# A change to a kernel

A Trainium2 kernel in Tile. Each change is traced through the code before it is run; then its result is given, and at the end why.

## The inputs

The reference program's inputs, by name, type and shape:

~~~text
x: float32 [4, 512, 512]
ctx_512: float32 [4, 512, 128]
g_xattn: float32 [2]
g_ffn: float32 [2]
L0_xattn_Wq: float32 [128, 128]
L0_xattn_Wk: float32 [128, 128]
L0_xattn_gamma_raw: float32 []
L0_ffn_w_gate: float32 [2048, 512]
L0_ffn_w_up: float32 [2048, 512]
L0_ffn_w_down: float32 [512, 2048]
L1_xattn_Wq: float32 [2048, 512]
L1_xattn_w_kc_q: float32 [16, 128, 384]
L1_xattn_w_kc_kv: float32 [16, 128, 128]
L1_xattn_W_qr: float32 [16, 384, 64]
L1_xattn_W_kr: float32 [16, 128, 64]
L1_xattn_Wo: float32 [512, 2048]
L1_ffn_w_norm: float32 [512]
L1_ffn_w_gv: float32 [4096, 512]
L1_ffn_w_out: float32 [512, 2048]
~~~

## The kernel

This version passes the check below.

~~~python
import math
from contextlib import ExitStack
import concourse.bass as bass
import concourse.tile as tile
from concourse import mybir
from concourse.masks import make_identity
from concourse._compat import with_exitstack
F32 = mybir.dt.float32
BF = mybir.dt.bfloat16
AF = mybir.ActivationFunctionType
ALU = mybir.AluOpType
AX = mybir.AxisListType
P = 128
B, S, D = 4, 512, 512
NT = S // P
NC = D // P
FF = 2048
NF = FF // P
DC = 128
NH = 16
DQ = 384
TOPK = max(1, int(S * 0.3))
SIM_SCALE = 1.0 / (math.sqrt(32.0) * 4.0)
EPS = 1e-5
MAGIC = 12582912.0
GONE = -3.0e38
F8 = mybir.dt.float8e4
@with_exitstack
def flamingo_kernel(
    ctx: ExitStack,
    tc: tile.TileContext,
    x, cx, cxT, g_x, g_f, gamma_raw,
    wq0T, wk0T, gateT, upT, downT,
    wqh, wkcq, wkckv, wqr, wkr, woT,
    w_norm, gvT, outT,
    had, cosq, sinq, cosk, sink,
    out,
):
    nc = tc.nc
    const = ctx.enter_context(tc.tile_pool(name="const", bufs=1))
    small = ctx.enter_context(tc.tile_pool(name="small", bufs=4))
    xp = ctx.enter_context(tc.tile_pool(name="xp", bufs=8))
    dram = ctx.enter_context(tc.tile_pool(name="dram", bufs=1, space=bass.MemoryType.DRAM))
    bp = ctx.enter_context(tc.tile_pool(name="bg", bufs=1))
    hp = ctx.enter_context(tc.tile_pool(name="heads", bufs=2))
    wp = ctx.enter_context(tc.tile_pool(name="attn", bufs=2))
    ps = ctx.enter_context(tc.tile_pool(name="ps", bufs=4, space=bass.MemoryType.PSUM))
    pst = ctx.enter_context(tc.tile_pool(name="pst", bufs=2, space=bass.MemoryType.PSUM))
    psb = ctx.enter_context(tc.tile_pool(name="psb", bufs=2, space=bass.MemoryType.PSUM))
    def mm_ps(name):
        return ps.tile([P, 512], F32, tag="mm", name=name)
    def tr_ps(name):
        return pst.tile([P, 4, P], F32, tag="tr", name=name)
    alone = [True]
    turn_of = {"tr": 0, "big": 0, "front": 0}
    def mine(kind, every):
        turn_of[kind] += 1
        return not alone[0] or turn_of[kind] % every == 0
    def bg_ps(name):
        return psb.tile([P, 512], F32, tag="bg", name=name)
    def gate_ps(name):
        return mm_ps(name) if alone[0] else bg_ps(name)
    def bg_tr(name, dt=F32):
        if mine("tr", 4):
            return psb.tile([P, 4, P], dt, tag="bg", name=name)
        return pst.tile([P, 4, P], dt, tag="tr", name=name)
    def two_k(tag, bufs, name):
        return bp.tile([P, 512], F32, tag=tag, name=name, bufs=bufs)
    def front_t(name):
        if mine("front", 2):
            return two_k("front", 3, name)
        return wp.tile([P, 512], F32, tag="pp", name=name, bufs=7)
    def gate_t(name):
        if alone[0]:
            return wp.tile([P, 512], F32, tag="ro", name=name, bufs=7)
        return two_k("gate", 2, name)
    def back_t(name):
        return two_k("back", 2, name)
    def big(name):
        turn_of["big"] += 1
        if not alone[0] or turn_of["big"] % 5 in (1, 3, 0):
            return bp.tile([P, FF], F32, tag="big", name=name, bufs=3)
        t = wp.tile([P, NT, S], F32, tag="pT", name=name)
        return t.rearrange("p j s -> p (j s)")
    ident = const.tile([P, P], F32, tag="ident", name="ident")
    make_identity(nc, ident)
    identb = const.tile([P, P], BF, tag="identb", name="identb")
    nc.vector.tensor_copy(identb, ident)
    ones = const.tile([P, P], F32, tag="ones", name="ones")
    nc.vector.memset(ones, 1.0)
    magic = const.tile([P, 2], F32, tag="magic", name="magic")
    nc.vector.memset(magic[:, 0:1], MAGIC)
    nc.vector.memset(magic[:, 1:2], -MAGIC)
    had_sb = const.tile([P, P], F32, tag="had", name="had_sb")
    nc.scalar.dma_start(had_sb, had)
    wqk = const.tile([P, 2, DC], F32, tag="wqk", name="wqk")
    nc.scalar.dma_start(wqk[:, 0, :], wq0T)
    nc.scalar.dma_start(wqk[:, 1, :], wk0T)
    cos_q = const.tile([P, 3, S], F32, tag="cosq", name="cos_q")
    sin_q = const.tile([P, 3, S], F32, tag="sinq", name="sin_q")
    gx_raw = const.tile([P, 5], F32, tag="graw", name="gx_raw")
    nc.scalar.dma_start(gx_raw[:, 0:2], g_x.partition_broadcast(P))
    nc.scalar.dma_start(gx_raw[:, 2:4], g_f.partition_broadcast(P))
    nc.scalar.dma_start(gx_raw[:, 4:5], gamma_raw.partition_broadcast(P))
    gt = const.tile([P, 4], F32, tag="gt", name="gt")
    nc.scalar.activation(gt, gx_raw[:, 0:4], AF.Tanh)
    tgx0, tgx1, tgf0, tgf1 = (gt[:, i : i + 1] for i in range(4))
    gam = const.tile([P, 1], F32, tag="gam", name="gam")
    nc.scalar.activation(gam, gx_raw[:, 4:5], AF.Sigmoid)
    c_keep = const.tile([P, 1], F32, tag="ck", name="c_keep")
    nc.vector.tensor_scalar(c_keep, gam, -1.0, 1.0, ALU.mult, ALU.add)
    nc.vector.tensor_tensor(c_keep, c_keep, tgx0, ALU.mult)
    c_new = const.tile([P, 1], F32, tag="cn", name="c_new")
    nc.vector.tensor_scalar(c_new, gam, 0.5, tgx0, ALU.mult, ALU.mult)
    def drain(gen):
        try:
            while True:
                next(gen)
        except StopIteration as e:
            return e.value
    def rsqrt_cols(v, n, name):
        w = small.tile([P, n], F32, tag="rs_w", name=f"w_{name}")
        r = small.tile([P, n], F32, tag="rs_r", name=f"r_{name}")
        t = small.tile([P, n], F32, tag="rs_t", name=f"t_{name}")
        nc.vector.tensor_scalar(w, v, EPS, None, ALU.add)
        nc.scalar.activation(t, w, AF.Sqrt)
        nc.vector.reciprocal(r, t)
        nc.vector.tensor_tensor(t, r, r, ALU.mult)
        nc.vector.tensor_tensor(t, t, w, ALU.mult)
        nc.vector.tensor_scalar(t, t, -0.5, 1.5, ALU.mult, ALU.add)
        nc.vector.tensor_tensor(r, r, t, ALU.mult)
        return r
    def ln_stats(tiles, name):
        k = len(tiles)
        st = small.tile([P, k, 6], F32, tag=f"ln_st{k}", name=f"st_{name}")
        mv = small.tile([P, k, 2], F32, tag=f"ln_mv{k}", name=f"mv_{name}")
        for j, t in enumerate(tiles):
            nc.vector.bn_stats(st[:, j, :], t)
            nc.vector.bn_aggr(mv[:, j, :], st[:, j, :])
        return mv, rsqrt_cols(mv[:, :, 1], k, name)
    def ln_tile(dst, src, j, mv, r):
        nc.vector.tensor_scalar(
            dst, src, mv[:, j, 0:1], r[:, j : j + 1], ALU.subtract, ALU.mult
        )
    def scales(amax, mul, name):
        m = small.tile([P, 1], F32, tag="as_m", name=f"m_{name}")
        nc.vector.tensor_scalar(m, amax, mul, EPS, ALU.mult, ALU.max)
        sc = small.tile([P, 1], F32, tag="as_s", name=f"s_{name}")
        nc.vector.reciprocal(sc, m)
        nc.vector.tensor_scalar(sc, sc, 127.0, mul, ALU.mult, ALU.mult)
        return m, sc
    def turned(src, dst, n, name):
        for k in range(n):
            pt = bg_tr(f"ptq_{name}_{k}", BF)
            for c in range(4):
                nc.tensor.transpose(pt[:, c, :], src[:, (4 * k + c) * P : (4 * k + c + 1) * P], identb)
            nc.scalar.copy(dst[:, 4 * k : 4 * k + 4, :], pt)
    def unmagic(dst, src):
        if alone[0]:
            nc.scalar.activation(dst, src, AF.Identity, bias=magic[:, 1:2])
        else:
            nc.vector.tensor_scalar(dst, src, MAGIC, None, ALU.subtract)
    marks = {}
    def ternary(specs, names, hold):
        found = []
        def piece(src, inner, i, name):
            t = big(f"{name}{i}")
            marks["load"] = nc.sync.dma_start(
                t if inner == 1 else t.rearrange("p (c o) -> p c o", c=inner), src(i)
            )
            return t
        for (src, inner, n, dst, count), name in zip(specs, names):
            acc = small.tile([P, n], F32, tag=f"wacc{n}", name=f"acc_{name}")
            held = []
            for i in range(n):
                t = piece(src, inner, i, f"sa_{name}")
                held.append(t)
                junk = bp.tile([P, FF], BF, tag="q", name=f"ja_{name}{i}") if hold else t
                nc.scalar.activation(junk, t, AF.Abs, accum_out=acc[:, i : i + 1])
                yield 4.0
            tot = small.tile([P, 1], F32, tag="wtot", name=f"tot_{name}")
            nc.vector.tensor_reduce(tot, acc, AX.X, ALU.add)
            pt = bg_ps(f"pt_{name}")
            marks["sum"] = nc.tensor.matmul(pt[:, 0:1], ones, tot, start=True, stop=True)
            sc = const.tile([P, 1], F32, tag=f"ws_{name}", name=f"ws_{name}")
            nc.vector.tensor_scalar(sc, pt[:, 0:1], 1.0 / count, EPS, ALU.mult, ALU.max)
            inv = const.tile([P, 1], F32, tag=f"wi_{name}", name=f"wi_{name}")
            nc.vector.reciprocal(inv, sc)
            found.append(sc)
            for i in range(n):
                t = held[i] if hold else piece(src, inner, i, f"sb_{name}")
                nc.scalar.activation(t, t, AF.Identity, scale=inv, bias=magic[:, 0:1])
                marks["sign"] = nc.scalar.activation(
                    dst(i), t, AF.Sign, bias=magic[:, 1:2], saturate=False
                )
                yield 4.0
        return found
    def feed_weights(first, name):
        wa = bp.tile([P, NC, 2 * FF], F8, tag="wa", name=f"wa_{name}")
        wd = bp.tile([P, NF, D], F8, tag="wd", name=f"wd_{name}")
        down = (downT if first else outT).rearrange("(t c p) o -> t p c o", p=P, c=4)
        last = (
            lambda i: down[i], 4, NF // 4,
            lambda i: wd[:, 4 * i : 4 * i + 4, :].rearrange("p c o -> p (c o)"), FF * D,
        )
        if first:
            rows = lambda w: (lambda i: w[i * P : (i + 1) * P, :])
            specs = [
                (rows(gateT), 1, NC, lambda i: wa[:, i, FF:], FF * D),
                (rows(upT), 1, NC, lambda i: wa[:, i, :FF], FF * D),
                last,
            ]
            sg, su, sd = yield from ternary(specs, [f"{name}g", f"{name}u", f"{name}d"], True)
        else:
            part = lambda i: slice((i % 2) * FF, (i % 2 + 1) * FF)
            specs = [
                (
                    lambda i: gvT[(i // 2) * P : (i // 2 + 1) * P, part(i)], 1, 2 * NC,
                    lambda i: wa[:, i // 2, part(i)], 2 * FF * D,
                ),
                last,
            ]
            sg, sd = yield from ternary(specs, [f"{name}v", f"{name}d"], False)
            su = sg
        gd = const.tile([P, 1], F32, tag=f"gd_{name}", name=f"gd_{name}")
        nc.vector.tensor_tensor(gd, sd, tgf0 if first else tgf1, ALU.mult)
        return wa, wd, sg, su, gd
    def woven(*gens):
        live = list(gens)
        while live:
            for gen in list(live):
                try:
                    yield next(gen)
                except StopIteration:
                    live.remove(gen)
    def gated(u, zq, wa, dg, y):
        for o in range(4):
            pg = gate_ps(f"pg_{u}_{o}")
            pu = gate_ps(f"pu_{u}_{o}")
            for pw, at in ((pg, FF + o * 512), (pu, o * 512)):
                for c in range(NC):
                    nc.tensor.matmul(
                        pw, zq[:, c, :], wa[:, c, at : at + 512],
                        start=(c == 0), stop=(c == NC - 1),
                    )
            sg = gate_t(f"sg_{u}_{o}")
            nc.scalar.activation(sg, pg, AF.Silu, scale=dg)
            nc.vector.tensor_tensor(y[:, o * 512 : (o + 1) * 512], sg, pu, ALU.mult)
            yield 0.9
    reached = []
    def tiles(name, ready, wa, back, spread):
        def gate(j):
            zq, dg, du = ready[j]
            y = big(f"ya_{name}_{j}")
            return gated(f"{name}_{j}", zq, wa, dg, y), back(j, y, du)
        def go(gen, parts):
            for _ in range(parts):
                next(gen, None)
        if not alone[0]:
            last = iter(())
            for j in range(NT):
                if j == 2:
                    reached.append(name)
                front, behind = gate(j)
                yield from woven(front, last)
                last = behind
            yield from last
            return
        front, cur = gate(0)
        drain(front)
        last = None
        for j in range(NT):
            front, after = gate(j + 1) if j + 1 < NT else (iter(()), None)
            for k in range(8 if spread else 4):
                if spread:
                    go(cur, 1)
                if k % 2 == 0 or not spread:
                    go(front, 1)
                yield 0.0
            if spread:
                if last:
                    go(last, 4)
                go(cur, 4)
            else:
                go(cur, 4)
            if last:
                drain(last)
            last, cur = cur, after
        drain(last)
        yield 0.0
    def projected(u, z, mul, wd, gd, last):
        parts = 4 if alone[0] and last else 1
        amax = small.tile([P, 1], F32, tag="amax", name=f"amaxh_{u}")
        width = FF // parts
        part = lambda t, k: t[:, k * width : (k + 1) * width]
        if parts > 1:
            am = small.tile([P, parts], F32, tag="amp", name=f"amp_{u}", bufs=1)
            for k in range(parts):
                nc.vector.tensor_reduce(
                    am[:, k : k + 1], part(z, k), AX.X, ALU.max, apply_absolute_value=True
                )
            nc.vector.tensor_reduce(amax, am, AX.X, ALU.max)
        else:
            nc.vector.tensor_reduce(amax, z, AX.X, ALU.max, apply_absolute_value=True)
        yield 2.3
        m, sc = scales(amax, mul, f"h{u}")
        q = bp.tile([P, FF], BF, tag="q", name=f"q_{u}")
        if parts == 1:
            nc.vector.tensor_scalar(z, z, sc, MAGIC, ALU.mult, ALU.add)
            yield 1.9
            unmagic(q, z)
            yield 1.3
        else:
            for k in range(parts):
                nc.vector.tensor_scalar(part(z, k), part(z, k), sc, MAGIC, ALU.mult, ALU.add)
                unmagic(part(q, k), part(z, k))
            yield 1.6
            yield 1.6
        zT = bp.tile([P, NF, P], BF, tag="zT", name=f"zT_{u}")
        turned(q, zT, 4, f"h{u}")
        col = small.tile([P, 1], F32, tag="cols", name=f"col_{u}")
        nc.vector.tensor_scalar(col, m, 1.0 / 127.0, gd, ALU.mult, ALU.mult)
        yield 0.4
        pd = bg_ps(f"pd_{u}")
        for c in range(NF):
            nc.tensor.matmul(
                pd, zT[:, c, :], wd[:, c, :], start=(c == 0), stop=(c == NF - 1)
            )
        return pd, col
    xs = {}
    FILL = 800
    def adjacency(b):
        cT = front_t(f"cT_{b}")
        nc.sync.dma_start(cT, cxT[:, b * S : (b + 1) * S])
        proj = []
        for i in range(2):
            pq = bg_ps(f"pq_{b}_{i}")
            nc.tensor.matmul(pq, wqk[:, i, :], cT, start=True, stop=True)
            t = bp.tile([P, S], F32, tag=f"qk{i}", name=f"qk{i}_{b}")
            nc.scalar.copy(t, pq)
            proj.append(t)
        qT, kT = proj
        if alone[0]:
            adj = hp.tile([P, NT, S], F32, tag="hT", name=f"adj_{b}", bufs=1)
        else:
            adj = big(f"adj_{b}").rearrange("p (j s) -> p j s", j=NT)
        rounds = (TOPK + 7) // 8
        at = (TOPK - 1) % 8
        for two in range(0, NT, 2):
            if two == (0 if alone[0] else NT - 2):
                for k in range(NT):
                    t = xp.tile([P, D], F32, tag="x", name=f"x{b}_{k}")
                    nc.sync.dma_start(t, x[(b * NT + k) * P : (b * NT + k + 1) * P, :])
                    xs[b, k] = t
            pair = range(two, two + 2)
            sims, works, m8 = {}, {}, {}
            for j in pair:
                i = f"{b}_{j}"
                psim = bg_ps(f"psim_{i}")
                nc.tensor.matmul(psim, qT[:, j * P : (j + 1) * P], kT, start=True, stop=True)
                sims[j] = gate_t(f"sim_{i}")
                nc.scalar.activation(sims[j], psim, AF.Copy, scale=SIM_SCALE)
                works[j] = back_t(f"work_{i}")
            cur = dict(sims)
            for r in range(rounds):
                with tc.high_priority(offset=-FILL):
                    for j in pair:
                        m8[j] = small.tile([P, 8], F32, tag="m8", name=f"m8_{b}_{j}_{r}")
                        nc.vector.max(m8[j], cur[j])
                yield 1.3
                with tc.high_priority(offset=-FILL):
                    if r < rounds - 1:
                        for j in pair:
                            nc.vector.match_replace(works[j], m8[j], cur[j], GONE)
                            cur[j] = works[j]
                yield 1.4
            for j in pair:
                sg = front_t(f"sig_{b}_{j}")
                nc.scalar.activation(sg, sims[j], AF.Sigmoid)
                nc.vector.scalar_tensor_tensor(
                    adj[:, j, :], sims[j], m8[j][:, at : at + 1], sg, ALU.is_ge, ALU.mult
                )
        mv, r = ln_stats([xs[b, j] for j in range(NT)], f"a{b}")
        kr = small.tile([P, NT], F32, tag="ckr", name=f"ckr_{b}")
        nc.vector.tensor_scalar(kr, r, c_keep, None, ALU.mult)
        km = small.tile([P, NT], F32, tag="ckm", name=f"ckm_{b}")
        nc.vector.scalar_tensor_tensor(km, mv[:, :, 0], -1.0, kr, ALU.mult, ALU.mult)
        nc.vector.tensor_scalar(kr, kr, 1.0, None, ALU.add)
        yield 5.0
        for j in range(NT):
            i = f"{b}_{j}"
            pt = gate_ps(f"padj_{i}").rearrange("p (k q) -> p k q", k=NT)
            for k in range(NT):
                nc.tensor.transpose(pt[:, k, :], adj[:, k, j * P : (j + 1) * P], ident)
            if alone[0]:
                nc.scalar.activation(
                    xs[b, j], xs[b, j], AF.Identity, bias=km[:, j : j + 1], scale=kr[:, j : j + 1]
                )
            else:
                nc.vector.tensor_scalar(
                    xs[b, j], xs[b, j], kr[:, j : j + 1], km[:, j : j + 1], ALU.mult, ALU.add
                )
            sym = front_t(f"sym_{i}")
            nc.vector.tensor_tensor(sym, adj[:, j, :], pt.rearrange("p k q -> p (k q)"), ALU.add)
            nc.vector.scalar_tensor_tensor(
                xs[b, j], sym, c_new, xs[b, j], ALU.mult, ALU.add
            )
            yield 2.0
    def butterfly(src, dst, pat, parts):
        s4 = src.rearrange(pat, t=2, **parts)
        d4 = dst.rearrange(pat, t=2, **parts)
        return (
            (d4[:, :, 0, :], s4[:, :, 0, :], s4[:, :, 1, :], ALU.add),
            (d4[:, :, 1, :], s4[:, :, 0, :], s4[:, :, 1, :], ALU.subtract),
        )
    def feed0(b, w):
        wa, wd, s_gate, s_up, gd = w
        quick = alone[0]
        if not quick:
            mv, r = ln_stats([xs[b, j] for j in range(NT)], f"f{b}")
            yield 4.5
        ready = []
        for j in range(NT):
            u = f"f{b}_{j}"
            n = front_t(f"n_{u}")
            h = front_t(f"h_{u}")
            if quick:
                mv, r = ln_stats([xs[b, j]], f"f{b}_{j}")
                ln_tile(n, xs[b, j], 0, mv, r)
            else:
                ln_tile(n, xs[b, j], j, mv, r)
            for src, dst, g in ((n, h, 2), (h, n, 1)):
                for args in butterfly(src, dst, "p (g t q) -> p g t q", {"g": g}):
                    (nc.vector if quick else nc.gpsimd).tensor_tensor(*args)
            pt = bg_tr(f"pn_{u}")
            for c in range(NC):
                nc.tensor.transpose(pt[:, c, :], n[:, c * P : (c + 1) * P], ident)
            hT_ = front_t(f"hT_{u}")
            nc.scalar.copy(hT_, pt.rearrange("p c q -> p (c q)"))
            pz = bg_ps(f"pza_{u}")
            for c in range(NC):
                cols = slice(c * P, (c + 1) * P)
                nc.tensor.matmul(pz[:, cols], hT_[:, cols], had_sb, start=True, stop=True)
            amax = small.tile([P, 1], F32, tag="amax", name=f"amaxa_{u}")
            nc.vector.tensor_reduce(amax, pz, AX.X, ALU.max, apply_absolute_value=True)
            yield 1.2
            m, sc = scales(amax, 1.0 / math.sqrt(D), f"a{u}")
            dg = small.tile([P, 1], F32, tag="dg", name=f"dg_{u}", bufs=6)
            nc.vector.tensor_scalar(dg, m, 1.0 / 127.0, s_gate, ALU.mult, ALU.mult)
            du = small.tile([P, 1], F32, tag="du", name=f"du_{u}", bufs=6)
            nc.vector.tensor_scalar(du, m, 1.0 / 127.0, s_up, ALU.mult, ALU.mult)
            nc.vector.tensor_scalar(h, pz, sc, MAGIC, ALU.mult, ALU.add)
            q = bp.tile([P, D], BF, tag="qa", name=f"qa_{u}")
            unmagic(q, h)
            zq = bp.tile([P, NC, P], BF, tag="zq", name=f"zq_{u}", bufs=4)
            turned(q, zq, 1, f"a{u}")
            ready.append((zq, dg, du))
            yield 2.0
        def back(j, ya, du):
            u = f"f{b}_{j}"
            yb = big(f"yb_{u}")
            for src, dst, g in ((ya, yb, 8), (yb, ya, 4), (ya, yb, 2), (yb, ya, 1)):
                for args in butterfly(src, dst, "p (g t q) -> p g t q", {"g": g}):
                    nc.vector.tensor_tensor(*args)
                    yield 1.3
            for k in range(4):
                pt = bg_tr(f"ph_{u}_{k}")
                for c in range(4):
                    at = (4 * k + c) * P
                    nc.tensor.transpose(pt[:, c, :], ya[:, at : at + P], ident)
                hT_ = back_t(f"yT_{u}_{k}")
                nc.scalar.copy(hT_, pt.rearrange("p c q -> p (c q)"))
                pz = bg_ps(f"pzh_{u}_{k}")
                for c in range(4):
                    cols = slice(c * P, (c + 1) * P)
                    nc.tensor.matmul(pz[:, cols], hT_[:, cols], had_sb, start=True, stop=True)
                nc.scalar.activation(
                    yb[:, k * 512 : (k + 1) * 512], pz, AF.Copy, scale=1.0 / math.sqrt(FF)
                )
                yield 0.3
            pd, col = yield from projected(u, yb, du, wd, gd, j == NT - 1)
            nc.vector.scalar_tensor_tensor(xs[b, j], pd, col, xs[b, j], ALU.mult, ALU.add)
            yield 0.8
        yield from tiles(f"f{b}", ready, wa, back, True)
    def feed1(b, w, wn):
        wa, wd, s_gv, _, gd = w
        xr = []
        for j in range(NT):
            if (b, j) in spilled:
                t = xp.tile([P, D], F32, tag="x", name=f"xr{b}_{j}")
                nc.sync.dma_start(t, spilled[b, j])
            else:
                t = xs[b, j]
            xr.append(t)
        mv, r = ln_stats(xr, f"g{b}")
        v = small.tile([P, NT], F32, tag="rms_v", name=f"rv_{b}")
        nc.vector.tensor_tensor(v, r, r, ALU.mult)
        nc.vector.tensor_tensor(v, v, mv[:, :, 1], ALU.mult)
        rr = rsqrt_cols(v, NT, f"rms{b}")
        quick = alone[0]
        if quick:
            cols = small.tile([P, 4, NT], F32, tag="g_cols", name=f"gc_{b}", bufs=1)
            ca, cc, ka, kc = (cols[:, k, :] for k in range(4))
            nc.vector.tensor_tensor(ca, r, rr, ALU.mult)
            nc.vector.scalar_tensor_tensor(cc, mv[:, :, 0], -1.0, ca, ALU.mult, ALU.mult)
        yield 5.5
        ready = []
        for j in range(NT):
            u = f"g{b}_{j}"
            n = front_t(f"n_{u}")
            if quick:
                nc.scalar.activation(
                    n, xr[j], AF.Identity, bias=cc[:, j : j + 1], scale=ca[:, j : j + 1]
                )
                nc.vector.tensor_tensor(n, n, wn, ALU.mult)
            else:
                ln_tile(n, xr[j], j, mv, r)
                nc.vector.scalar_tensor_tensor(xr[j], n, tgf1, xr[j], ALU.mult, ALU.add)
                nc.vector.scalar_tensor_tensor(n, n, rr[:, j : j + 1], wn, ALU.mult, ALU.mult)
            amax = small.tile([P, 1], F32, tag="amax", name=f"amaxg_{u}")
            nc.vector.tensor_reduce(amax, n, AX.X, ALU.max, apply_absolute_value=True)
            yield 2.7
            m, sc = scales(amax, 1.0, f"g{u}")
            du = small.tile([P, 1], F32, tag="du", name=f"du_{u}", bufs=6)
            nc.vector.tensor_scalar(du, m, 1.0 / 127.0, s_gv, ALU.mult, ALU.mult)
            nc.vector.tensor_scalar(n, n, sc, MAGIC, ALU.mult, ALU.add)
            q = bp.tile([P, D], BF, tag="qa", name=f"qa_{u}")
            unmagic(q, n)
            zq = bp.tile([P, NC, P], BF, tag="zq", name=f"zq_{u}", bufs=4)
            turned(q, zq, 1, f"g{u}")
            ready.append((zq, du, du))
            yield 1.8
        if quick:
            nc.vector.tensor_scalar(ka, r, tgf1, None, ALU.mult)
            nc.vector.tensor_tensor(kc, ka, mv[:, :, 0], ALU.mult)
            nc.vector.tensor_scalar(ka, ka, 1.0, None, ALU.add)
        def back(j, y, du):
            u = f"g{b}_{j}"
            if quick:
                nc.vector.tensor_scalar(
                    xr[j], xr[j], ka[:, j : j + 1], kc[:, j : j + 1], ALU.mult, ALU.subtract
                )
            pd, col = yield from projected(u, y, du, wd, gd, j == NT - 1)
            res = back_t(f"res_{u}")
            nc.vector.scalar_tensor_tensor(res, pd, col, xr[j], ALU.mult, ALU.add)
            i = b * NT + j
            nc.sync.dma_start(out[i * P : (i + 1) * P, :], res)
            yield 0.8
        yield from tiles(f"g{b}", ready, wa, back, False)
    NG = NH // 2
    kv, hT = {}, {}
    om_d, kr_d = {}, {}
    spilled = {}
    def ahead():
        cos_k = wp.tile([P, NT, DC], F32, tag="rs", name="cos_k", bufs=3)
        nc.gpsimd.dma_start(cos_k, cosk)
        sin_k = wp.tile([P, NT, DC], F32, tag="rs", name="sin_k", bufs=3)
        nc.gpsimd.dma_start(sin_k, sink)
        kvT = []
        hf = DC // 2
        for b in range(B):
            cb = wp.tile([P, NT, DC], F32, tag="qh", name=f"cb_{b}")
            nc.gpsimd.dma_start(cb, cx[b * S : (b + 1) * S, :].rearrange("(j p) d -> p j d", p=P))
            t = const.tile([P, NT, DC], F32, tag=f"kv{b}", name=f"kv_{b}")
            nc.gpsimd.tensor_tensor(t, cb, cos_k, ALU.mult)
            rt = wp.tile([P, NT, DC], F32, tag="rs", name=f"rt_{b}", bufs=3)
            nc.gpsimd.tensor_tensor(rt[:, :, :hf], cb[:, :, hf:], sin_k[:, :, :hf], ALU.mult)
            nc.gpsimd.tensor_tensor(rt[:, :, hf:], cb[:, :, :hf], sin_k[:, :, hf:], ALU.mult)
            nc.gpsimd.tensor_tensor(t, t, rt, ALU.add)
            kv[b] = t
        yield
        for h in range(NH):
            wv = hp.tile([P, DC], F32, tag="wk", name=f"wv_{h}", bufs=3)
            nc.sync.dma_start(wv, wkckv[h])
            wo = wp.tile([P, D], F32, tag="rs", name=f"wo_{h}", bufs=3)
            nc.sync.dma_start(wo, woT[h])
            po = mm_ps(f"pO_{h}")
            nc.tensor.matmul(po, wv, wo, start=True, stop=True)
            om = wp.tile([P, D], F32, tag="cxo", name=f"oms_{h}", bufs=3)
            nc.scalar.copy(om, po)
            d = dram.tile([P, D], F32, tag=f"om{h}", name=f"omd_{h}")
            nc.gpsimd.dma_start(d, om)
            om_d[h] = d
            yield
        for b in range(B):
            pt = tr_ps(f"pkv_{b}")
            for j in range(NT):
                nc.tensor.transpose(pt[:, j, :], kv[b][:, j, :], ident)
            tT = two_k("gate", 2, f"kvT_{b}") if b < 2 else hp.tile([P, S], F32, tag="om", name=f"kvT_{b}")
            nc.scalar.copy(tT, pt.rearrange("p j q -> p (j q)"))
            kvT.append(tT)
            yield
        for g in range(NG):
            wk = hp.tile([P, P], F32, tag="wk", name=f"wk_{g}", bufs=3)
            nc.sync.dma_start(wk, wkr[g])
            for b in range(B):
                pk = mm_ps(f"pk_{b}_{g}")
                nc.tensor.matmul(pk, wk, kvT[b], start=True, stop=True)
                k = wp.tile([P, S], F32, tag="cxo", name=f"krs_{b}_{g}", bufs=3)
                nc.scalar.copy(k, pk)
                d = dram.tile([P, S], F32, tag=f"kr{b}_{g}", name=f"krd_{b}_{g}")
                nc.gpsimd.dma_start(d, k)
                kr_d[b, g] = d
                yield
    def hidden_T(b):
        mv, r = ln_stats([xs[b, j] for j in range(NT)], f"q{b}")
        t = hp.tile([P, NC, S], F32, tag="hT", name=f"hT_{b}", bufs=1)
        for j in range(NT):
            n = wp.tile([P, D], F32, tag="pp", name=f"nq_{b}_{j}", bufs=7)
            ln_tile(n, xs[b, j], j, mv, r)
            pt = tr_ps(f"phT_{b}_{j}")
            for c in range(NC):
                nc.tensor.transpose(pt[:, c, :], n[:, c * P : (c + 1) * P], ident)
            nc.scalar.copy(t[:, :, j * P : (j + 1) * P], pt)
        hT[b] = t
    def query_weights(b, g):
        u = f"{b}_{g}"
        wqs = []
        for i in range(2):
            wq = hp.tile([P, NC, P], F32, tag="wq", name=f"wq_{u}_{i}")
            nc.sync.dma_start(wq, wqh[2 * g + i])
            wqs.append(wq)
        wc = hp.tile([P, 6 * P], F32, tag="wc", name=f"wc_{u}", bufs=1)
        nc.sync.dma_start(wc, wkcq[g])
        wr = hp.tile([P, 3 * P], F32, tag="wr", name=f"wr_{u}", bufs=1)
        nc.sync.dma_start(wr, wqr[g])
        return wqs, wc, wr
    def out_weights(b, g):
        oms = []
        for h in (2 * g, 2 * g + 1):
            om = hp.tile([P, D], F32, tag="om", name=f"om_{b}_{h}")
            nc.sync.dma_start(om, om_d[h])
            oms.append(om)
        return oms
    def halves(o, lhs, rhs, **flags):
        nc.tensor.matmul(o[64:, :], lhs[1], rhs[1], skip_group_check=True, **flags)
        with tc.high_priority():
            nc.tensor.matmul(o[:64, :], lhs[0], rhs[0], skip_group_check=True, **flags)
    class Pair:
        def __init__(self, b, g):
            self.b, self.g, self.u = b, g, f"{b}_{g}"
            self.qhs, self.ros, self.pps = [], {}, {}
        def head(self, i):
            pq = mm_ps(f"pqh_{self.u}_{i}")
            for c in range(NC):
                nc.tensor.matmul(
                    pq, self.wqs[i][:, c, :], hT[self.b][:, c, :],
                    start=(c == 0), stop=(c == NC - 1),
                )
            qh = wp.tile([P, S], F32, tag="qh", name=f"qh_{self.u}_{i}")
            nc.scalar.copy(qh, pq)
            self.qhs.append(qh)
        def rope(self, i):
            both = []
            for o in range(2):
                pb = mm_ps(f"pb_{self.u}_{i}_{o}")
                at = (2 * i + o) * P
                nc.tensor.matmul(
                    pb, self.wc[:, at : at + P], self.qhs[i if i < 2 else o], start=True, stop=True
                )
                both.append(pb)
            for o in range(2):
                t = o if i < 2 else 2
                ro = wp.tile([P, S], F32, tag="ro", name=f"ro_{self.u}_{i}_{o}", bufs=7)
                rs = wp.tile([P, S], F32, tag="rs", name=f"rs_{self.u}_{i}_{o}", bufs=3)
                nc.vector.tensor_tensor(ro, both[o], cos_q[:, t, :], ALU.mult)
                if i < 2:
                    nc.vector.tensor_tensor(rs, both[1 - o], sin_q[:, t, :], ALU.mult)
                else:
                    for to, fro in ((slice(0, 64), slice(64, P)), (slice(64, P), slice(0, 64))):
                        nc.vector.tensor_tensor(rs[to, :], both[o][fro, :], sin_q[to, t, :], ALU.mult)
                nc.gpsimd.tensor_tensor(ro, ro, rs, ALU.add)
                self.ros[i, o] = ro
        def rotated(self):
            wr, ros, u = self.wr, self.ros, self.u
            self.kr = wp.tile([P, S], F32, tag="kr", name=f"kr_{u}", bufs=1)
            nc.sync.dma_start(self.kr, kr_d[self.b, self.g])
            pr = mm_ps(f"pr_{u}")
            for o in range(3):
                at = 2 * o * 64
                halves(
                    pr, (wr[:, at : at + 64], wr[:, at + 64 : at + P]),
                    (ros[0, o], ros[1, o]) if o < 2 else (ros[2, 0], ros[2, 1]),
                    start=(o == 0), stop=(o == 2),
                )
            self.qr = wp.tile([P, S], F32, tag="qr", name=f"qr_{u}", bufs=1)
            nc.scalar.copy(self.qr, pr)
            self.pT = [
                wp.tile([P, NT, S], F32, tag="pT", name=f"pT_{u}_{i}") for i in range(2)
            ]
        def scores(self, j):
            pss = []
            for i in range(2):
                half = slice(64 * i, 64 * i + 64)
                p = mm_ps(f"pss_{self.u}_{i}_{j}")
                args = (p, self.qr[half, j * P : (j + 1) * P], self.kr[half, :])
                if i == 0:
                    nc.tensor.matmul(*args, start=True, stop=True)
                else:
                    with tc.high_priority():
                        nc.tensor.matmul(*args, start=True, stop=True)
                pss.append(p)
            for i in range(2):
                v = f"{self.u}_{i}_{j}"
                nm = small.tile([P, 1], F32, tag="nm", name=f"nm_{v}")
                nc.vector.tensor_reduce(nm, pss[i], AX.X, ALU.max, negate=True)
                pp = wp.tile([P, S], F32, tag="pp", name=f"pp_{v}", bufs=7)
                sm = small.tile([P, 1], F32, tag="sm", name=f"sm_{v}")
                nc.scalar.activation(pp, pss[i], AF.Exp, bias=nm, accum_out=sm)
                rs = small.tile([P, 1], F32, tag="rsm", name=f"rsm_{v}")
                nc.vector.reciprocal(rs, sm)
                nc.scalar.activation(pp, pp, AF.Copy, scale=rs)
                self.pps[i, j] = pp
        def turn(self, j):
            for i in range(2):
                pt = tr_ps(f"ppt_{self.u}_{i}_{j}")
                pp = self.pps.pop((i, j))
                for l in range(NT):
                    nc.tensor.transpose(pt[:, l, :], pp[:, l * P : (l + 1) * P], ident)
                nc.scalar.copy(self.pT[i][:, :, j * P : (j + 1) * P], pt)
        def attended(self):
            self.cxo = []
            for i in range(2):
                pc = mm_ps(f"pc_{self.u}_{i}")
                for l in range(NT):
                    nc.tensor.matmul(
                        pc, kv[self.b][:, l, :], self.pT[i][:, l, :],
                        start=(l == 0), stop=(l == NT - 1),
                    )
                cxo = wp.tile([P, S], F32, tag="cxo", name=f"cxo_{self.u}_{i}", bufs=3)
                nc.scalar.copy(cxo, pc)
                self.cxo.append(cxo)
        def added(self):
            for j in range(NT):
                po = mm_ps(f"po_{self.u}_{j}")
                for i in range(2):
                    nc.tensor.matmul(
                        po, self.cxo[i][:, j * P : (j + 1) * P], self.oms[i],
                        start=(i == 0), stop=(i == 1),
                    )
                t = xs[self.b, j]
                nc.vector.scalar_tensor_tensor(t, po, tgx1, t, ALU.mult, ALU.add)
    def begin(b, g):
        p = Pair(b, g)
        p.wqs, p.wc, p.wr = query_weights(b, g)
        return p
    def attention(first):
        order = [(b, g) for b in range(B) for g in range(NG)]
        cur = first
        for at, (b, g) in enumerate(order):
            nxt = begin(*order[at + 1]) if at + 1 < len(order) else None
            cur.oms = out_weights(b, g)
            fresh = nxt is not None and nxt.b != b
            for j in range(NT):
                cur.scores(j)
                if nxt:
                    if j == 0:
                        if fresh:
                            hidden_T(nxt.b)
                        nxt.head(0)
                    elif j == 1:
                        nxt.rope(0)
                        nxt.head(1)
                    elif j == 2:
                        nxt.rope(1)
                    else:
                        nxt.rope(2)
                if j > 1:
                    cur.turn(j - 2)
                yield b, g
            cur.turn(NT - 2)
            cur.turn(NT - 1)
            if nxt:
                nxt.rotated()
            cur.attended()
            cur.added()
            if g == NG - 1 and b < B - 1:
                for j in range(NT):
                    d = dram.tile([P, D], F32, tag=f"xd{b}_{j}", name=f"xd_{b}_{j}")
                    nc.sync.dma_start(d, xs[b, j])
                    spilled[b, j] = d
            cur = nxt
    def step(gen, parts):
        for _ in range(parts):
            next(gen, None)
    a0, early, fw = adjacency(0), ahead(), feed_weights(True, "w0")
    step(early, 1)
    w0 = None
    for k in range(NT * ((TOPK + 7) // 8)):
        step(a0, 1)
        if k >= 8 and k % 2 == 0 and w0 is None:
            try:
                next(fw)
            except StopIteration as e:
                w0 = e.value
    w0 = w0 or drain(fw)
    behind = ExitStack()
    for ins in marks.values():
        behind.enter_context(tc.issue_after(ins.ins))
    with behind:
        step(early, 20)
    nc.scalar.dma_start(cos_q, cosq)
    nc.scalar.dma_start(sin_q, sinq)
    with tc.issue_after(marks["load"].ins):
        first = begin(0, 0)
    f0 = feed0(0, w0)
    step(a0, 1)
    for _ in range(NT):
        step(a0, 1)
        step(f0, 2)
    drain(a0)
    for _ in f0:
        step(early, 1)
    drain(early)
    hidden_T(0)
    first.head(0)
    first.head(1)
    for i in range(3):
        first.rope(i)
    first.rotated()
    alone[0] = False
    w1 = []
    def before(b):
        yield from adjacency(b)
        yield from feed0(b, w0)
    def last_weights():
        w1.append((yield from feed_weights(False, "w1")))
        wn = bp.tile([P, D], F32, tag="qk0", name="wn")
        nc.sync.dma_start(wn, w_norm.partition_broadcast(P))
        w1.append(wn)
        for b in range(B - 1):
            yield from feed1(b, *w1)
    total = B * NG * NT
    per = NG * NT
    jobs = [(before(b), 230.0, b * per - NT) for b in range(1, B)]
    jobs.append((last_weights(), 260.0, total))
    job = 0
    done, spent = 0, 0.0
    for _ in attention(first):
        done += 1
        while job < len(jobs):
            gen, cost, until = jobs[job]
            start = jobs[job - 1][2] if job else 0
            want = cost * (done - start) / (until - start)
            ended = False
            while spent < want or done >= until:
                if f"g{B - 2}" in reached:
                    break
                try:
                    spent += next(gen)
                except StopIteration:
                    ended = True
                    break
            if not ended:
                break
            if done < until:
                jobs[job] = (iter(()), 0.0, until)
                break
            job, spent = job + 1, 0.0
    rest = jobs[-1][0]
    while f"g{B - 2}" not in reached:
        next(rest)
    alone[0] = True
    for _ in feed1(B - 1, *w1):
        alone[0] = False
        step(rest, 2)
        alone[0] = True
    drain(rest)
def _hadamard(n):
    import numpy as np
    h = np.ones((1, 1), np.float32)
    while h.shape[0] < n:
        h = np.block([[h, h], [h, -h]])
    return np.ascontiguousarray(h, dtype=np.float32)
def _rope(length, dim):
    import numpy as np
    inv = np.float32(1.0) / np.power(
        np.float32(10000.0), np.arange(0, dim, 2, dtype=np.float32) / np.float32(dim)
    )
    f = np.arange(length, dtype=np.float32)[:, None] * inv.astype(np.float32)[None, :]
    return (
        np.repeat(np.sin(f), 2, axis=-1).astype(np.float32),
        np.repeat(np.cos(f), 2, axis=-1).astype(np.float32),
    )
def _constants():
    import numpy as np
    sin, cos = _rope(S, DQ)
    half = DQ // 2
    sign = np.where(np.arange(DQ) < half, -1.0, 1.0).astype(np.float32)
    sin = sin * sign
    order = np.concatenate(_query_chunks())
    q = lambda t: np.ascontiguousarray(t.T[order].reshape(3, P, S).transpose(1, 0, 2))
    cosq, sinq = q(cos), q(sin)
    sin, cos = _rope(S, DC)
    sin = sin * np.where(np.arange(DC) < DC // 2, -1.0, 1.0).astype(np.float32)
    k = lambda t: np.ascontiguousarray(t.reshape(NT, P, DC).transpose(1, 0, 2))
    return {"had": _hadamard(P), "cosq": cosq, "sinq": sinq, "cosk": k(cos), "sink": k(sin)}
def _query_chunks():
    import numpy as np
    half = DQ // 2
    a, c = np.arange(P), np.arange(P, half)
    return a, a + half, c, c + half
def _pair_columns(w):
    import numpy as np
    a, a1, c, c1 = _query_chunks()
    e, o = w[0::2], w[1::2]
    return np.concatenate(
        [w_[:, :, r] for w_, r in ((e, a), (e, a1), (o, a), (o, a1), (e, c), (e, c1), (o, c), (o, c1))],
        axis=2,
    )
def _pair_rows(w):
    import numpy as np
    a, a1, c, c1 = _query_chunks()
    last = np.concatenate([c, c1])
    return np.concatenate([w_[:, r] for r in (a, a1, last) for w_ in (w[0::2], w[1::2])], axis=2)
_OUT = ((B, S, D), "float32")
def kernel(**inputs):
    import numpy as np
    import concourse.bacc as bacc
    from concourse.bass_utils import run_bass_kernel_spmd as run
    a = {k: np.asarray(v) for k, v in inputs.items()}
    feeds = {
        "x": a["x"].reshape(B * S, D),
        "cx": a["ctx_512"].reshape(B * S, DC),
        "cxT": a["ctx_512"].reshape(B * S, DC).T,
        "g_x": a["g_xattn"],
        "g_f": a["g_ffn"],
        "gamma_raw": a["L0_xattn_gamma_raw"].reshape(1),
        "wq0T": a["L0_xattn_Wq"].T,
        "wk0T": a["L0_xattn_Wk"].T,
        "gateT": a["L0_ffn_w_gate"].T,
        "upT": a["L0_ffn_w_up"].T,
        "downT": a["L0_ffn_w_down"].T,
        "wqh": a["L1_xattn_Wq"].reshape(NH, P, NC, P).transpose(0, 3, 2, 1),
        "wkcq": _pair_columns(a["L1_xattn_w_kc_q"]),
        "wkckv": a["L1_xattn_w_kc_kv"],
        "wqr": _pair_rows(a["L1_xattn_W_qr"]),
        "wkr": a["L1_xattn_W_kr"].reshape(NH // 2, 2, DC, 64).transpose(0, 2, 1, 3).reshape(NH // 2, DC, P),
        "woT": a["L1_xattn_Wo"].T.reshape(NH, P, D),
        "w_norm": a["L1_ffn_w_norm"],
        "gvT": a["L1_ffn_w_gv"].T,
        "outT": a["L1_ffn_w_out"].T,
        **_constants(),
    }
    nc = bacc.Bacc("TRN2", target_bir_lowering=False, num_devices=1)
    arrays, args = {}, {}
    for name, v in feeds.items():
        v = np.ascontiguousarray(v)
        arrays[f"in_{name}"] = v
        args[name] = nc.dram_tensor(
            f"in_{name}", v.shape, mybir.dt.from_np(v.dtype), kind="ExternalInput"
        ).ap()
    args["out"] = nc.dram_tensor(
        "out_0", (B * S, D), F32, kind="ExternalOutput"
    ).ap()
    with tile.TileContext(nc) as tc:
        flamingo_kernel(tc, **args)
    r = run(nc, [arrays], core_ids=[0])
    return r.results[0]["out_0"].reshape(B, S, D)
~~~

## The check

Each version is built for the chip and then run in the instruction-level simulator with its race detector on. The run must end, and the outputs must be finite and agree with the reference within bounds. A version can fail by a data race, a semaphore race, a deadlock, NaN or inf, wrong values, a read of memory that it has not written, or a refusal by the build. The simulator fills memory that was never written with NaN and refuses most reads of bytes that still belong to an earlier tile. Tile gives a tile its slot at its first write; tiles of one tag take their slots in the order in which the code first writes them, while other ready work may be reordered; a deadlock over slots is found when the kernel is built. The race detector takes semaphore waits and drains, with what follows from them, as order. Queue order serves between TensorE's matmuls and transposes, except in the row-tile case below; on another engine it does not order a compute instruction's write after an earlier compute instruction's read, whatever the distance. It also counts as data races, when nothing orders them, two engines on one PSUM bank and 32-partition quadrant, reads included; two matmuls from different row tiles of one tiling mode into one bank and quadrant; and two Pool instructions in which different Q7 cores both read or both write the same 16 partitions, the cores being counted from each operand's start partition. A wait on an engine's compute instruction covers its earlier compute instructions. Most reads of SBUF or PSUM bytes last written under another tensor's name are refused, padding included.

## Change 1, to the kernel above

~~~diff
--- before.py
+++ after.py
@@ -556,7 +556,6 @@
         nc.gpsimd.dma_start(cos_k, cosk)
         sin_k = wp.tile([P, NT, DC], F32, tag="rs", name="sin_k", bufs=3)
         nc.gpsimd.dma_start(sin_k, sink)
-        kvT = []
         hf = DC // 2
         for b in range(B):
             cb = wp.tile([P, NT, DC], F32, tag="qh", name=f"cb_{b}")
@@ -582,26 +581,28 @@
             nc.gpsimd.dma_start(d, om)
             om_d[h] = d
             yield
-        for b in range(B):
-            pt = tr_ps(f"pkv_{b}")
-            for j in range(NT):
-                nc.tensor.transpose(pt[:, j, :], kv[b][:, j, :], ident)
-            tT = two_k("gate", 2, f"kvT_{b}") if b < 2 else hp.tile([P, S], F32, tag="om", name=f"kvT_{b}")
-            nc.scalar.copy(tT, pt.rearrange("p j q -> p (j q)"))
-            kvT.append(tT)
+        yield from keys(0)
+    def keys(b):
+        pt = bg_tr(f"pkv_{b}")
+        for j in range(NT):
+            nc.tensor.transpose(pt[:, j, :], kv[b][:, j, :], ident)
+        kvT = two_k("gate", 2, f"kvT_{b}")
+        nc.scalar.copy(kvT, pt.rearrange("p j q -> p (j q)"))
+        yield
+        for g in range(NG):
+            wk = hp.tile([P, P], F32, tag="wk", name=f"wk_{b}_{g}", bufs=3)
+            nc.sync.dma_start(wk, wkr[g])
+            pk = gate_ps(f"pk_{b}_{g}")
+            nc.tensor.matmul(pk, wk, kvT, start=True, stop=True)
+            if alone[0]:
+                k = wp.tile([P, S], F32, tag="cxo", name=f"krs_{b}_{g}", bufs=3)
+            else:
+                k = front_t(f"krs_{b}_{g}")
+            nc.scalar.copy(k, pk)
+            d = dram.tile([P, S], F32, tag=f"kr{b}_{g}", name=f"krd_{b}_{g}")
+            nc.gpsimd.dma_start(d, k)
+            kr_d[b, g] = d
             yield
-        for g in range(NG):
-            wk = hp.tile([P, P], F32, tag="wk", name=f"wk_{g}", bufs=3)
-            nc.sync.dma_start(wk, wkr[g])
-            for b in range(B):
-                pk = mm_ps(f"pk_{b}_{g}")
-                nc.tensor.matmul(pk, wk, kvT[b], start=True, stop=True)
-                k = wp.tile([P, S], F32, tag="cxo", name=f"krs_{b}_{g}", bufs=3)
-                nc.scalar.copy(k, pk)
-                d = dram.tile([P, S], F32, tag=f"kr{b}_{g}", name=f"krd_{b}_{g}")
-                nc.gpsimd.dma_start(d, k)
-                kr_d[b, g] = d
-                yield
     def hidden_T(b):
         mv, r = ln_stats([xs[b, j] for j in range(NT)], f"q{b}")
         t = hp.tile([P, NC, S], F32, tag="hT", name=f"hT_{b}", bufs=1)
@@ -798,7 +799,7 @@
     for ins in marks.values():
         behind.enter_context(tc.issue_after(ins.ins))
     with behind:
-        step(early, 20)
+        step(early, 25)
     nc.scalar.dma_start(cos_q, cosq)
     nc.scalar.dma_start(sin_q, sinq)
     with tc.issue_after(marks["load"].ins):
@@ -821,7 +822,12 @@
     alone[0] = False
     w1 = []
     def before(b):
-        yield from adjacency(b)
+        k = keys(b)
+        for n, cost in enumerate(adjacency(b)):
+            yield cost
+            if n % 6 == 6 - 1:
+                step(k, 1)
+        drain(k)
         yield from feed0(b, w0)
     def last_weights():
         w1.append((yield from feed_weights(False, "w1")))
~~~

### Trace

1. The diff, hunk by hunk.
- `ahead()` loses `kvT = []`.
- The loop that transposed all four batches and the loop over `g` with `b` inside are removed. They used PSUM tags "tr" and "mm", SBUF tags "gate", "om", "wk" and "cxo", and the DRAM tiles `kr{b}_{g}`.
- A generator `keys(b)` is added. It uses `bg_tr`, `two_k("gate", 2, ...)`, "wk", `gate_ps`, "cxo" or `front_t`, and the same DRAM tags. `ahead` ends with `yield from keys(0)`.
- `step(early, 20)` becomes 25.
- `before(b)` weaves `keys(b)` into `adjacency(b)`, one step per six yields, then drains it before `feed0`.

2. Count of `early`. The new `ahead` yields 1 after the kv part, 16 in the head loop, 1 after the transposes and 8 over `g`, which is 26. `step(early, 1)` and `step(early, 25)` take 26, so every `keys(0)` instruction falls inside `with behind:`. The later `step(early, 1)` calls and `drain(early)` only meet the end of the generator.

3. `keys(0)` with `alone[0]` True. `bg_tr` picks psb or pst by turn, `gate_ps` gives `mm_ps`, and `k` takes "cxo". In this phase `gate_t` uses `wp` tag "ro", so the two "gate" slots of `bp` are held by nobody else. `kvT_0` takes one and is released after its eight matmuls. `kv[0]` is written by the gpsimd ops before the first yield of `ahead`. This part closes.

4. Does `kr_d[b, g]` exist when `rotated` reads it for b = 1? The first job has `until = b * per - NT` = 32 - 4 = 28, and `spent < want or done >= until` runs it to its end once `done` is 28. `rotated` for (1, 0) is reached after the four yields of (0, 7), at done = 32. The Python key is set, and `drain(k)` covers any remainder. No KeyError.

5. `keys(1)` under `alone[0] = False`. `gate_ps` returns `bg_ps`, `bg_tr` returns psb tag "bg" (`mine` returns True when not alone), and `front_t` returns `two_k("front", 3, name)`. `kvT` is always `two_k("gate", 2, ...)`. Now `gate_t` also returns `two_k("gate", 2, name)`, so `kvT_1` shares two slots with the tiles of `sims`.

6. Yield numbers of `adjacency(1)`. TOPK = int(153.6) = 153, so rounds = 160 // 8 = 20. Each round yields twice, hence a pair covers 40 yields: n = 0..39 for rows 0 and 1, n = 40..79 for rows 2 and 3. `n % 6 == 5` fires at n = 5, 11, 17, 23, 29, 35, then 41, 47, 53. The first step emits the transposes and the copy to `kvT_1`. Steps at 11, 17, 23, 29 and 35 emit g = 0 to 4. Those at 41, 47 and 53 emit g = 5 to 7.

7. Who holds "gate" at n = 5? For the pair (0, 1), `sims[j] = gate_t(f"sim_{i}")` wrote sim_1_0 and sim_1_1: both slots. Are they dead by n = 5? `cur = dict(sims)` is replaced by `works` after round 0, but after the rounds come `nc.scalar.activation(sg, sims[j], AF.Sigmoid)` and the `scalar_tensor_tensor` with `sims[j]`. Those are written after n = 39 resumes, so both sims live to the end of the pair. `nc.scalar.copy(kvT, ...)` therefore needs sim_1_0 or sim_1_1 to be released, which needs the sigmoid of that row and its `adj` write.

8. On its own that is only a delay: the copy may wait while the rounds proceed on VectorE. Whether the sigmoid needs something behind that copy is the question. Its output is `sg = front_t(f"sig_{b}_{j}")`, tag "front", three slots. Order of first writes in this tag for b = 1: cT_1, then krs_1_0 at n = 11, krs_1_1 at 17, krs_1_2 at 23, krs_1_3 at 29, krs_1_4 at 35, and only then sig_1_0 and sig_1_1.

9. Tiles of one tag are first written in code order, so sig_1_0 cannot take a slot before krs_1_0 to krs_1_4 have been written. krs_1_0 is written by `nc.scalar.copy(k, pk)`. `pk` comes from `nc.tensor.matmul(pk, wk, kvT, ...)`, which reads `kvT_1`.

10. Chain closed: sig_1_0 ← krs_1_0 written ← pk_1_0 ← kvT_1 written ← slot of sim_1_0 released ← the sigmoid that writes sig_1_0. A free third "front" slot does not help, since the block is the order of first writes, not the count. Reordering of other ready work cannot break it either, as every link is a data dependence, a slot release or the tag order. `high_priority(offset=-FILL)` covers only `max` and `match_replace`.

11. Could the weaving vary so that the sigmoid comes first? The step points depend on n alone, not on attention progress, and `before(1)` is always driven through n = 35 before n = 40. The cycle is thus in every build of this code, and repeats for b = 2 and 3.

12. Remaining places. PSUM "bg" order is pq, pq, psim_0, psim_1, pkv, pk_0 to pk_4, then psim_2 and psim_3. These wait behind the same blocked chain and add no separate first fault. Operands are legal: the matmuls write PSUM, ScalarE evacuates, and Pool touches only DRAM and SBUF through DMA, consistent with the Trainium skill's PSUM page, which bars GpSimd from PSUM. `wk` has three slots and short lives. SBUF adds no tag, only reuse of existing ones, so no space sum is needed.

13. Weighing. The `keys(0)` half holds together. The `keys(1)` half holds a circular wait between tags "gate" and "front", certain on any schedule and met while the slots are assigned, before simulation. A deadlock found at build is expected, ahead of any race or value fault.

Verdict before the run: it deadlocks (chance of passing: 4 in 100).

### Result

The version deadlocked.

~~~text
DeadlockException: Deadlock detected!
Tile x2_0_5501 (needed by I-5502, InstDMACopy from kernel.py::353) is waiting for a slot of tag 'x' of pool 'xp' (bufs=8); all of that tag's slots are held by x0_0_163, x0_1_165, x0_2_167, x0_3_169, x1_0_2430, x1_1_2432, x1_2_2434, x1_3_2436.
Tile wk_1_3_2293 (needed by I-2294, InstDMACopy from kernel.py::594) is waiting for a slot of tag 'wk' of pool 'heads' (bufs=3); all of that tag's slots are held by wk_1_0_2015, wk_1_1_2087, wk_1_2_2161.
Tile kvT_1_1954 (needed by I-1955, InstTensorCopy from kernel.py::590) is waiting for a slot of tag 'gate' of pool 'bg' (bufs=2); all of that tag's slots are held by sim_1_0_1923, sim_1_1_1928.
Tile wq_1_1_0_5245 (needed by I-5246, InstDMACopy from kernel.py::622) is waiting for a slot of tag 'wq' of pool 'heads' (bufs=2); all of that tag's slots are held by wq_1_0_0_4833, wq_1_0_1_4835.
Tile wc_1_1_5249 (needed by I-5250, InstDMACopy from kernel.py::625) is waiting for a slot of tag 'wc' of pool 'heads' (bufs=1); all of that tag's slots are held by wc_1_0_4837.
Tile wr_1_1_5251 (needed by I-5252, InstDMACopy from kernel.py::627) is waiting for a slot of tag 'wr' of pool 'heads' (bufs=1); all of that tag's slots are held by wr_1_0_4839.
Tile om_1_0_5253 (needed by I-5254, InstDMACopy from kernel.py::633) is waiting for a slot of tag 'om' of pool 'heads' (bufs=2); all of that tag's slots are held by om_0_14_4841, om_0_15_4843.
If the tiles on a line above must be live at the same time, raise bufs= for their tag or give some of them another tag.
  line 962, in kernel: with tile.TileContext(nc) as tc:
~~~

## Trying a fix

Steps 7 to 10 found it: the message's "gate" line has kvT_1_1954 waiting on sim_1_0_1923 and sim_1_1_1928, and its "wk" line shows the stalled matmuls. kvT needs a slot whose release does not lie behind later "front" writes; "front" itself, written before krs, supplies that.

~~~diff
--- before.py
+++ after.py
@@ -587,5 +587,5 @@
         for j in range(NT):
             nc.tensor.transpose(pt[:, j, :], kv[b][:, j, :], ident)
-        kvT = two_k("gate", 2, f"kvT_{b}")
+        kvT = two_k("gate", 2, f"kvT_{b}") if alone[0] else front_t(f"kvT_{b}")
         nc.scalar.copy(kvT, pt.rearrange("p j q -> p (j q)"))
         yield
~~~

The order in "front" becomes cT, kvT, krs 0 to 4, two sig tiles, krs 5 to 7, two more sig tiles. kvT keeps one of three slots until its eighth matmul; krs and sig rotate through the other two, each freed by a DMA or by the adj write, so the cycle is gone. The tile size and slot counts stay. The remaining risk is a fault in the slots of "bg" or across the woven jobs that this deadlock hid; their releases all appear to lead forward. Chance of passing: 88 in 100.

The patched version passed the check.

The run confirms that the slot cycle is gone and that no hidden fault shows in the check; the patched version was not run on a chip. The patch cures the fault and keeps the weaving. It gives up one of three "front" slots from n = 5 until the last matmul on kvT, stepped at n = 53. By the code, draining `keys(b)` before `adjacency(b)` would also break the cycle, at the cost of the weaving.

## Why change 1 failed

The rule that decides the case is stated with the check: tiles of one tag are first written in code order, so a free slot does not let a later tile pass an earlier one that is blocked. Before the change, all four kvT tiles were written in `ahead()` under `alone[0] = True`, when the sims took tag "ro", and the krs tiles took "cxo". Neither stood between the sims and their sigmoid.

On a chip. The build stops while the instructions are being ordered, so no program exists and nothing reaches a chip.

The trace in hindsight. Steps 7 to 10 decided it and hold: both "gate" slots held by the sims until after n = 39, and five krs tiles ahead of sig_1_0 in "front".

The failing result settles step 7. The "front" link of steps 8 to 10 is not named in it and rests on the stated tag order; the patched version fits it, since it leaves krs ahead of sig and only takes kvT out of "gate". The repeat for b = 2 and 3 in step 11 was not reached in the failing version.

To carry over. When a generator is woven into another that shares its tags, list each shared tag's first writes in code order and check whether a slot's holder needs, for its last reader, a tile queued behind one that depends on the tile waiting for that slot.
